# A change to a kernel

A Trainium2 kernel in raw Bass. Each change is traced through the code before it is run; then its result is given, and at the end why.

## The kernel

This version passes the check below. Parts that the changes do not touch are left out, as marked.

~~~python
import numpy as np
import concourse.bass as bass
from concourse import mybir
F32 = mybir.dt.float32
F32R = mybir.dt.float32r
I32 = mybir.dt.int32
ALU = mybir.AluOpType
ACT = mybir.ActivationFunctionType
AX_X = mybir.AxisListType.X
P = 128
BATCH, SEQ, DM = 4, 256, 512
TOK = BATCH * SEQ
TT = TOK // P
KM = DM // P
HALF = 512
D_IN, N_ST, K_CONV, RANK = 1024, 16, 4, 32
KI = D_IN // P
# ... lines 18 to 21 left out
HEADS, GROUPS, HD = 32, 8, 128
HPG = HEADS // GROUPS
QT = SEQ // P
# ... lines 25 to 29 left out
C_ID, C_COS, C_SIN = 0, P, P + SEQ
C_COSK, C_SINK, C_MASK, C_END = P + 2 * SEQ, P + 3 * SEQ, P + 4 * SEQ, 2 * P + 4 * SEQ
V_CW = 0
# ... lines 33 to 38 left out
KB = 1024
class Places:
    def __init__(self, nc, tag, start, end):
        self.nc, self.tag, self.at, self.end = nc, tag, start, end
    def __call__(self, name, shape, dt=F32):
# ... lines 44 to 48 left out
class Stretches:
    def __init__(self, nc, *stretches):
        self.places = [Places(nc, f"stretch{i}", a, b) for i, (a, b) in enumerate(stretches)]
    def __call__(self, name, shape, dt=F32):
        size = int(np.prod(shape[1:])) * 4
        for p in self.places:
            if p.at + size <= p.end:
                return p(name, shape, dt)
        raise ValueError(f"no room for {name}")
# ... lines 58 to 66 left out
def at_least(eng, sem, value):
    if isinstance(value, int) and value <= 0:
        return
    eng.wait_ge(sem, value)
def paired_steps(eng, n, step, head=3, tail=0):
# ... lines 72 to 86 left out
def cols(i, width):
    return bass.ds(i * width, width)
# ... lines 89 to 107 left out
def finish_phase(nc, tag, M, place, K, hidden=None, gate=None, w_raw=None, acc=None,
                 out_scale=None, last_out=None, norm_only=False, ahead=(), x_loads=(), halves=None, next_split=(), next_products=()):
    signals = Signals(nc)
    sem = lambda n: signals(f"{tag}_{n}")
# ... lines 112 to 132 left out
    small = place("small", [P, 2, 32])
    tmp = place("tmp", [P, DM])
    xn = [place(f"xn{i}", [P, DM]) for i in range(2)]
    ident = M.const[:, C_ID:C_ID + P]
    ps_y = [M.ps[:, 2 * i + 1, :] for i in range(2)]
# ... lines 138 to 391 left out
def widen_phase(nc, tag, M, place, F, kind, raw_dram, base_dram=None, hidden=None,
                x_conv=None, gate=None, scales=None, coeff=None, second=None, diff=None, raw=None, base=None, ahead=(), next_w=None, begun=None):
    signals = Signals(nc)
    sem = lambda n: signals(f"{tag}_{n}")
# ... lines 396 to 415 left out
        at, held = place.at, F * DM * 4
# ... lines 417 to 419 left out
        place.at = at + held
# ... lines 421 to 423 left out
        M.next_halves = [next_wh[:, k, :] for k in range(F)], [next_wl[:, k, :] for k in range(F)]
        M.next_range = at, at + held
# ... lines 426 to 430 left out
    ps = [[M.ps[:, 4 * s + 2 * a:4 * s + 2 * a + 2, :].rearrange("p a c -> p (a c)") for a in range(2)] for s in range(2)]
    with nc.Block() as block:
# ... lines 433 to 547 left out
        def _(dve):
# ... lines 549 to 551 left out
            def whole(f, s):
                at_least(dve, w_sign, f + 1)
                for a, lo, hi in ((0, 0, WC // 2), (1, WC // 2, WC), (2, WC, RC)):
                    src = full[s][:, lo:hi]
                    dst = second[0][:, bass.ds(f, 1), :].rearrange("p a c -> p (a c)") if a == 2 else src
                    ins = nc.vector.scalar_tensor_tensor(dst, src, coeff[:, a:a + 1], base[s][:, lo:hi], ALU.mult, ALU.add)
                ins.then_inc(w_full, 1)
            def step(f, s):
# ... lines 560 to 567 left out
                if kind == "ssm":
                    m = mid[s][:, :].rearrange("p (b t) -> p b t", b=BATCH)
                    src = ps[s][0].rearrange("p (b t) -> p b t", b=BATCH)
                    for j in range(1, K_CONV):
                        at_least(dve, tap, 4 * f + j)
                        nc.vector.scalar_tensor_tensor(m[:, :, j:SEQ], src[:, :, 0:SEQ - j],
                                                       M.vec[:, bass.ds(f * K_CONV + V_CW + K_CONV - 1 - j, 1)],
                                                       m[:, :, j:SEQ], ALU.mult, ALU.add).then_inc(tap, 1)
                else:
# ... lines 577 to 579 left out
                    nc.vector.scalar_tensor_tensor(hidden[:, bass.ds(f, 1), :].rearrange("p a c -> p (a c)"), ps[s][1],
                                                   sc, mid[s % len(mid)][:, :], ALU.mult, ALU.mult).then_inc(second_done, 1)
# ... lines 582 to 586 left out
            if kind != "ssm":
                dve.wait_ge(second_done, F)
# ... lines 589 to 606 stand in the diff
    bm_in, cm_in, raw_ready, squared, mean_ready, eps_added = (sem("bm_in"), sem("cm_in"), sem("raw_ready"), sem("squared"),
                                                               sem("mean_ready"), sem("eps_added"))
    rooted, inverse, normed, kept, stored = sem("rooted"), sem("inverse"), sem("normed"), sem("kept"), sem("bc_stored")
    a_exp, a_done, pad_zero, pre = sem("a_exp"), sem("a_done"), sem("pad_zero"), sem("pre")
# ... lines 611 to 617 stand in the diff
    log1p = M.scratch32
    ps_b = M.ps[:, 0:2, :].rearrange("p a (c q) -> p (a c) q", q=P)
    ps_x = M.ps[0:NX, 0:2, :].rearrange("p a c -> p (a c)")
    ps_m = M.ps[0:NX, 2:4, :].rearrange("p a c -> p (a c)")
    ps_dt = [M.ps[:, 4 + i, :] for i in range(4)]
    size_act_by = lambda i: sum(j <= i for j in SIZE_ACT)
    size_dve_by = lambda i: i + 1 - size_act_by(i)
    bias = lambda f: M.vec[:, V_BDT + f:V_BDT + f + 1]
# ... lines 626 to 700 stand in the diff
                nc.gpsimd.tensor_tensor(flat_x[:, cols(s, SEQ)], flat_x[:, cols(s, SEQ)], flat_gate[:, cols(s, SEQ)],
# ... lines 702 to 783 stand in the diff
                nc.scalar.activation(log_part(h, f), ps_dt[i % 4], ACT.Abs, bias=bias(f)).then_inc(size_act, 1)
            def decline(i):
                h, f = i // KI, i % KI
                if i in SIZE_ACT:
                    act.wait_ge(size_act, size_act_by(i))
                    nc.scalar.activation(log_part(h, f), log_part(h, f), ACT.Exp, scale=-1.0).then_inc(exped, 1)
# ... lines 790 to 796 left out
            for h in range(2):
                act.wait_ge(raw_ready, h + 1)
                nc.scalar.activation(sq[:, halves[h]], ps_x[:, halves[h]], ACT.Square).then_inc(squared, 1)
                nc.scalar.activation(raw[:, halves[h]], ps_x[:, halves[h]], ACT.Copy).then_inc(kept, 1)
# ... lines 801 to 805 left out
                decline(i - 1)
            decline(KI - 1)
# ... lines 808 to 814 stand in the diff
                decline(i)
            act.wait_ge(exped, PIECES)
            act.wait_ge(positive, PIECES)
            for i, f in enumerate(LOG_ORDER):
                at_least(act, dt_done, i - 1)
# ... lines 820 to 862 stand in the diff
                    dve.wait_ge(size_act, size_act_by(i))
                else:
                    dve.wait_ge(pre, i + 1)
                part = dt[:, 2 * h:2 * h + 2, f * SEQ:(f + 1) * SEQ]
                drawn = ps_dt[i % 4].rearrange("p (b t) -> p b t", t=SEQ)
                nc.vector.tensor_scalar(part, drawn, bias(f), 0.0, ALU.add, ALU.max).then_inc(positive, 1)
                if i not in SIZE_ACT:
                    dve.wait_ge(positive, i + 1)
                    nc.vector.scalar_tensor_tensor(log_part(h, f).rearrange("p (b t) -> p b t", t=SEQ), part, -2.0, drawn,
                                                   ALU.mult, ALU.add).then_inc(size_dve, 1)
            def mean_eps(h):
                dve.wait_ge(mean_ready, h + 1)
                nc.vector.tensor_scalar(sq[:, halves[h]], ps_m[:, halves[h]], RMS_EPS, None, ALU.add).then_inc(eps_added, 1)
# ... lines 876 to 883 left out
            nc.vector.tensor_scalar(M.vec[:, V_AL:V_D], M.vec[:, V_AL:V_D], -1.0, None, ALU.mult).then_inc(a_done, 1)
# ... lines 885 to 891 left out
            dve.wait_ge(positive, PIECES)
            for i, f in enumerate(LOG_ORDER):
                dve.wait_ge(logged, i + 1)
# ... lines 895 to 954 stand in the diff
            for h in range(2):
                for k in range(KI):
                    if h == 1 and k == 2:
                        mean(0)
                    mm = nc.tensor.matmul(ps_x[:, halves[h]], wx[:, k, :], x_conv[:, 2 * h:2 * h + 2, k * SEQ:(k + 1) * SEQ],
                                          start=(k == 0), stop=(k == KI - 1))
                mm.then_inc(raw_ready, 1)
            mean(1)
            pe.wait_ge(pad_zero, 1)
            for i in range(PIECES):
# ... lines 965 to 967 left out
                if i == KI + 1:
                    for t in range(TT):
                        mm = nc.tensor.transpose(ps_b[:, t, :], ssm[:, t * P:(t + 1) * P], ident)
                    mm.then_inc(b_flipped, 1)
# ... lines 972 to 975 left out
                nc.tensor.matmul(ps_dt[i % 4], wdt[:, f * P:(f + 1) * P], ssm[:, halves[h]], start=True, stop=True).then_inc(pre, 1)
            pe.wait_ge(b_kept, 1)
            flip(0, 0)
            pe.wait_ge(diag_first, QT)
# ... lines 980 to 987 stand in the diff
    sem = lambda n: signals(f"kv_{n}")
    R = ROPE_HALF
    NF, VC = 3 * KM, GROUPS * HD
    BUFS = 4
# ... lines 992 to 995 left out
    RING = 3
# ... lines 997 to 1002 left out
    rows, total, coeff_done = sem("diff_rows"), sem("diff_total"), sem("coeff_done")
# ... lines 1004 to 1007 left out
    table = lambda c: M.const[:, c:c + SEQ].rearrange("p (b t) -> p b t", b=1).broadcast_to((P, BATCH, SEQ))
    ps = [M.ps[:, 2 * s:2 * s + 2, :].rearrange("p a c -> p (a c)") for s in range(BUFS)]
# ... lines 1010 to 1015 left out
    with nc.Block() as block:
        @block.sync
        def _(sp):
            for it, (kind, i) in enumerate(items):
# ... lines 1020 to 1022 left out
                src, dst = (w_kv[:, i * KM * P:(i + 1) * KM * P], raw[it % RING][:, 0:KM * P]) if kind == "step" else (w_v[:, i, :], raw[it % RING][:, :])
# ... lines 1024 to 1159 left out
def attention_mlp_phase(nc, M, place, raw, wqh, wql, K, V, acc, wq, wo, w_mlp, b_mlp, hidden, down, mid,
                        mw_raw, mw_base, mwh, mwl, xn, down_halves):
    signals = Signals(nc)
    sem = lambda n: signals(f"att_{n}")
    U = GROUPS * BATCH
    SCALE = float(HD) ** -0.5
# ... lines 1166 to 1169 left out
    flipped, p_hi, p_lo, v_hi, v_lo, summed, o_hi, o_lo, o_prod, added = (
        sem("flipped"), sem("p_hi"), sem("p_lo"), sem("v_hi"), sem("v_lo"), sem("summed"), sem("o_hi"), sem("o_lo"),
        sem("o_prod"), sem("added"))
# ... lines 1173 to 1194 left out
    mx, nm, sums, inv = (place(n, [P, 8]) for n in ("mx", "nm", "sums", "inv"))
    small = place("ln", [P, TT, 22])
    ident = M.const[:, C_ID:C_ID + P]
    ps_q = M.ps[:, 0:2, :].rearrange("p a c -> p (a c)")
    s0 = M.ps[:, 2, :].rearrange("p (h k) -> p h k", h=HPG)
    s1 = M.ps[:, 3:5, :].rearrange("p a (h k) -> p (a h) k", k=SEQ)
    X = [M.ps[:, 5 + i, :] for i in range(3)]
    turned_p = [M.ps[:, 2 + i, :] for i in range(3)]
    ps_t = [M.ps[:, i % 2, :] for i in range(TT)]
    HALVES = ((0, 0, 2, 3), (1, 0, 4, 7), (0, 1, 5, 6), (1, 1, 2, 3))
# ... lines 1205 to 1231 left out
            def load(g):
                if not isinstance(g, int):
                    sp.wait_ge(wo_lo, g)
                    sp.dma_start(raw[:, :], wq[:, cols(g, KM * QC)]).then_inc(raw_in, 16)
                at_least(sp, wq_lo, g)
                sp.dma_start(raw[:, :], wo[:, cols(g, HPG * DM)]).then_inc(raw_in, 16)
# ... lines 1238 to 1352 left out
            def body(g, b):
                if more(g, b):
                    queries(*after(g, b))
                behind = (g, b - 1) if b > 0 else (g - 1, BATCH - 1)
                any_behind = b > 0 or not (isinstance(g, int) and g == 0)
                early = HPG if ending(g, b, BATCH - 1) else HPG // 2
                if any_behind:
                    output(*behind, 0)
                    output(*behind, 1, 0, early)
                flips(g, b)
                if any_behind and early < HPG:
                    output(*behind, 1, early)
                attend(g, b)
                if more(g, b):
                    scores(*after(g, b))
# ... lines 1368 to 1473 left out
            def body(g, b):
                v = g * BATCH + b
                if more(g, b):
                    turn(*after(g, b))
                if b == 2 and not (isinstance(g, int) and g == GROUPS - 1):
                    query_weights(g + 1)
                if ending(g, b, 1):
                    difference_sign(0)
                if ending(g, b, 2):
                    y_norm(0)
                    y_norm(1)
                    mlp_high(0)
                at_least(act, summed, v * 2)
                for i in range(3):
                    act.wait_ge(flipped, v * 3 + i + 1)
                    nc.scalar.activation(ph[:, i, :], turned_p[i], ACT.Copy).then_inc(p_hi, 1)
                if ending(g, b, BATCH - 1):
                    x_norm(0)
                    x_norm(1)
                at_least(act, o_prod, v * QT)
                for t, x in ((0, X[2]), (1, X[0])):
                    act.wait_ge(summed, v * 2 + t + 1)
                    nc.scalar.activation(oh[t], x, ACT.Copy).then_inc(o_hi, 1)
                    if ending(g, b, BATCH - 1) and t == 0:
                        y_norm(2)
                if more(g, b):
                    values_high(*after(g, b))
                if b == 0:
                    output_weights(g)
                if more(g, b):
                    exps(*after(g, b))
                if ending(g, b, 2):
                    difference_sign(1)
# ... lines 1507 to 1572 left out
            def body(g, b):
                if ending(g, b, 2):
                    y_scale(0)
                if more(g, b):
                    sine(*after(g, b))
                if b == 2 and not (isinstance(g, int) and g == GROUPS - 1):
                    pool.wait_ge(q_done, g * BATCH + b + 2)
                    query_weights(g + 1)
                if b == 0:
                    output_weights(g)
                if ending(g, b, 0):
                    difference(0)
                if ending(g, b, 2):
                    pool.wait_ge(q_done, U)
                    residual(0)
                    residual(1)
                    mlp_low(0)
                    difference(1)
# ... lines 1591 to 1697 left out
            def keep(f):
                dve.wait_ge(prod, 2 * f - 2)
                dve.wait_ge(gated, f - 1)
                nc.vector.scalar_tensor_tensor(hidden[:, f, :], ps_m[f % 2][1], 1.0, mid[:, :], ALU.mult, ALU.mult).then_inc(kept, 1)
# ... lines 1702 to 1705 left out
            def body(g, b):
                v = g * BATCH + b
                last = ending(g, b, BATCH - 1)
                behind = not (isinstance(v, int) and v == 0) and not last
                if more(g, b):
                    cosine(*after(g, b))
                if behind:
                    accumulate(v - 1, (b - 1) % BATCH, 0)
                for i in range(3):
                    dve.wait_ge(p_hi, v * 3 + i + 1)
                    nc.vector.tensor_tensor(pl[:, i, :], turned_p[i], f32(ph[:, i, :]), ALU.subtract).then_inc(p_lo, 1)
                if last:
                    x_shift(0)
                    y_moments_of(1)
                    whole(1)
                    y_shift(1)
                if more(g, b):
                    rotate(*after(g, b))
                if behind:
                    accumulate(v - 1, (b - 1) % BATCH, 1)
                for t, x in ((0, X[2]), (1, X[0])):
                    dve.wait_ge(o_hi, v * 2 + t + 1)
                    nc.vector.tensor_tensor(ol[t], x, f32(oh[t]), ALU.subtract).then_inc(o_lo, 1)
                if more(g, b):
                    values_low(*after(g, b))
                    maxima(*after(g, b))
                if ending(g, b, 1):
                    y_moments_of(0)
                    whole(0)
                    y_shift(0)
                if ending(g, b, 2):
                    whole_down(0)
                    for t in range(QT):
                        accumulate(v, b, t)
                if more(g, b):
                    probabilities(*after(g, b))
                if ending(g, b, 2):
                    x_moments_of(0)
# ... lines 1744 to 1790 left out
def program(nc, D, out, stop_after=None, taps=None):
    M = type("Memory", (), {})()
    M.ps = nc.alloc_psum_tensor("psum", [P, 8, HALF], F32)
    base = (nc.sbuf_base + 31) // 32 * 32
    end = nc.sbuf_usable_end // 32 * 32
    resident = Places(nc, "res", base, base + 6 * KB)
    M.const = resident("const", [P, C_END])
    M.ones = resident("ones", [P, P])
    M.half = resident("half", [P, 1])
    M.diff_sums = resident("diff_sums", [P, 3, N_SUMS])
    M.row_sums = resident("row_sums", [P, 3])
    M.coeff = resident("coeff", [P, 3])
    z = resident.at
    at = lambda tag, kb: Places(nc, tag, z + kb * KB, end)
    M.x = at("tok", 0)("x", [P, TT, DM])
    opnd = at("opnd", 16)
    M.xh, M.xl = opnd("xh", [P, KM, TOK], F32R), opnd("xl", [P, KM, TOK], F32R)
    M.scratch32 = at("scratch", 16)("s", [P, 8 * TOK])
    mamba = at("ssm", 48)
    x_conv = mamba("x_conv", [P, BATCH, KI * SEQ])
    gate = mamba("gate", [P, BATCH, KI * SEQ])
    dt = mamba("dt", [P, BATCH, KI * SEQ])
    M.vec = mamba("vec", [P, V_END])
    free = (mamba.at - z + KB - 1) // KB
    par = at("par", free)
# ... lines 1816 to 1825 stand in the diff
    sc = [gu("gate_s", [P, F0]), gu("up_s", [P, F0])]
    kv = Places(nc, "kvr", end - 12 * KB, end)
# ... lines 1828 to 1836 left out
    finish_phase(nc, "n0", M, at("n0", free), 0, norm_only=True,
                 x_loads=[(t, M.x[:, t:u, :], tokens[:, t:u, :]) for t, u in ((1, 2), (2, 4), (4, TT))],
                 ahead=step_weights(in_raw, D["w_in"], 2 * KM * P) + [(M.vec[:, :], D["vec"]), (M.const[:, P:], D["const"][:, P:])])
    if stop_after == "n0": return M
    widen_phase(nc, "in", M, ssm_in, KI, "ssm", D["w_in"], x_conv=x_conv, gate=gate, raw=in_raw,
# ... lines 1842 to 1848 stand in the diff
    hidden = mlp("hidden", [P, F0, TOK])
    down_at = mlp.at
    down = mlp("down", [P, F0, DM], I32)
    down_low = Places(nc, "down_low", down_at, mlp.at)("wl", [P, F0, DM], F32R)
    scale_row = mlp("down_s", [P, DM])
    mlp0 = mlp.at
# ... lines 1855 to 1861 stand in the diff
                 next_products=[(4 * i + 2 * a, i, part(mi_wh[i], a), part(mi_wl[i], a)) for i in range(2) for a in range(2)],
                 ahead=step_weights(gu_raw, D["w_gu"], 2 * KM * P) + [(sc[0][:, :], D["gate_s"]), (sc[1][:, :], D["up_s"]),
                                                                        (down[:, :, :], D["w_down"]),
# ... lines 1865 to 1882 left out
    K, V = att("k", [P, GROUPS, TOK]), att("v", [P, TT, GROUPS * HD])
    M.K, M.V, M.ch = K, V, ch
# ... lines 1885 to 1888 left out
    place = Stretches(nc, (z + 64 * KB, z + 80 * KB), (z + 144 * KB, z + 176 * KB), (query.at, end))
# ... lines 1890 to 1902 left out
    last = Stretches(nc, (z + 16 * KB, z + 48 * KB), (z + 82 * KB, z + 100 * KB), (z + 176 * KB, z + 196 * KB))
# ... lines 1904 to 1966 left out
    D = {n: nc.dram_tensor(f"in_{n}", v.shape, mybir.dt.from_np(v.dtype), kind="ExternalInput").ap() for n, v in arrays.items()}
    D["bc"] = nc.dram_tensor("bc_rows", (BATCH, 2 * N_ST, SEQ), F32).ap()
# ... lines 1969 to 1972 left out
~~~

## The check

Each version is built for the chip and then run in the instruction-level simulator with its race detector on. The run must end, and the outputs must be finite and agree with the reference within bounds. A version can fail by a data race, a semaphore race, a deadlock, NaN or inf, wrong values, a read of memory that it has not written, or a refusal by the build. The simulator fills memory that was never written with NaN and refuses most reads of bytes that still belong to an earlier tile.

## Change 1, to the kernel above

~~~diff
--- before.py
+++ after.py
@@ -589,18 +589,22 @@
             if diff is not None:
                 dve.wait_ge(next_lo, F)
     signals.close()
-def scan_phase(nc, M, place, par, x_conv, gate, dt, bc_dram, bm, cm, b_turned, diag, w_next, w_next_dram, wx, wdt, block_mean):
+def scan_phase(nc, M, place, par, x_conv, gate, dt, bc_dram, bm, cm, b_turned, diag, more_decay, w_next, w_next_dram, wx, wdt, block_mean):
     signals = Signals(nc)
     sem = lambda n: signals(f"scan_{n}")
-    NH, QUADS, NC = N_ST // 2, 4, 2
+    NC, PAIRS, SLOTS, OWN = 2, 7, 3, 2
+    NT = NC * PAIRS
+    OWN_AT = (1, 4)
+    BANK, DECAY = (0, 1, 2, 3, 0, 4, 2, 3, 1, 4, 0, 3, 2, 4), (0, 1, 2, 0, 1, 2, 0, 1, 2, 3, 0, 1, 2, 3)
     CW = NC * SEQ
     HW = 2 * CW
     TILES = BATCH * KI
     w_in = sem("next_weight_in")
-    b_in, c_in = [sem("b_in0"), sem("b_in1")], [sem("c_in0"), sem("c_in1")]
-    c_own_in = [sem("c_own_in0"), sem("c_own_in1")]
+    b_in, c_in = sem("b_in"), [sem(f"c_in{h}") for h in range(SLOTS)]
+    c_own_in = [sem(f"c_own_in{i}") for i in range(OWN)]
     heads_zero, u_ready, u_flipped, u_turned = sem("heads_zero"), sem("u_ready"), sem("u_flipped"), sem("u_turned")
     inflow_pool, inflow_pe, decayed, scanned = sem("inflow_pool"), sem("inflow_pe"), sem("decayed"), sem("scanned")
+    decayed_first, y_copied, y_back = sem("decayed_first"), sem("y_copied"), sem("y_back")
     weighted, weighted_pool = sem("weighted"), sem("weighted_pool")
     summed, summed_pool, finished, skip_ready = sem("summed"), sem("summed_pool"), sem("finished"), sem("skip_ready")
     gated = sem("gated")
@@ -611,7 +615,7 @@
     size_act, size_dve, positive, exped = sem("magnitude_act"), sem("magnitude_dve"), sem("positive"), sem("exped")
     logged, dt_done, b_flipped, b_kept, diag_first = (sem("logged"), sem("dt_done"), sem("b_flipped"), sem("b_kept"),
                                                       sem("diag_first"))
-    B_OWN = RANK + NH
+    B_OWN = RANK + NC
     PIECES, LOG_ORDER = 2 * KI, (6, 0, 1, 7, 2, 3, 4, 5)
     SIZE_ACT = tuple(range(KI)) + (KI + 2, KI + 5)
     raw, sq, ssm = par("raw", [NX, TOK]), par("sq", [NX, TOK]), par("ssm", [P, TOK])
@@ -626,75 +630,81 @@
     ps_log = [M.ps[:, 1 + 4 * i:3 + 4 * i, :].rearrange("p a c -> p (a c)") for i in range(2)]
     log_part = lambda h, f: log1p[:, f * TOK + h * HALF:f * TOK + (h + 1) * HALF]
     halves = [slice(h * HALF, (h + 1) * HALF) for h in range(2)]
-    diag_made = [sem("diag_made0"), sem("diag_made1")]
-    shared = [[M.scratch32[:, (2 * r + h) * HW:(2 * r + h + 1) * HW] for h in range(2)] for r in range(2)]
-    own = [M.scratch32[:, 4 * HW + i * CW:4 * HW + (i + 1) * CW] for i in range(QUADS)]
-    small = [M.scratch32[:, 6 * HW + i * SEQ:6 * HW + (i + 1) * SEQ] for i in range(6)]
-    u, xd, ut = small[0:2], small[2:4], small[4:6]
-    decay_shared = [M.ps[:, 1 + i, :] for i in range(2)]
-    decay_own = [M.scratch32[:, 7 * HW + CW:8 * HW], place("decay", [P, CW])[:, :]]
-    state = [M.ps[:, 3 + i, :] for i in range(QUADS)]
+    diag_made = sem("diag_made")
+    slot = [[M.scratch32[:, r * HW:(r + 1) * HW] for r in range(2)]] + [[M.scratch32[:, h * HW:(h + 1) * HW]] * 2 for h in (2, 3)]
+    own = [M.scratch32[:, 4 * HW + i * CW:4 * HW + (i + 1) * CW] for i in range(OWN)]
+    small = [M.scratch32[:, 6 * HW + i * SEQ:6 * HW + (i + 1) * SEQ] for i in range(7)]
+    u, ut, xd, y_kept = small[0:2], small[2:4], small[4:6], small[6]
+    decay_first = M.ps[:, 1, :]
+    decay = [M.scratch32[:, 5 * HW + i * CW:5 * HW + (i + 1) * CW] for i in range(2)] + [d[:, :] for d in more_decay]
+    state = [M.ps[:, b, :] for b in (3, 4, 2, 5, 6)]
     by_state = lambda ap: ap.rearrange("p (n t) -> p n t", t=SEQ)
     ident = M.const[:, C_ID:C_ID + P]
-    ps_y = [M.ps[:, 7 * i, 0:SEQ] for i in range(2)]
-    ps_u = [M.ps[:, 7 * i, SEQ:HALF] for i in range(2)]
+    ps_y = [M.ps[:, 7, i * SEQ:(i + 1) * SEQ] for i in range(2)]
+    ps_u, ps_back = M.ps[:, 0, 0:SEQ], M.ps[:, 0, SEQ:HALF]
     flat_x = x_conv[:, :, :].rearrange("p b c -> p (b c)")
     flat_dt = dt[:, :, :].rearrange("p b c -> p (b c)")
     flat_gate = gate[:, :, :].rearrange("p b c -> p (b c)")
-    quarter = lambda r, i: shared[r][i // 2][:, (i % 2) * CW:(i % 2 + 1) * CW]
+    half_slot = lambda r, x: slot[x // 2][r][:, (x % 2) * CW:(x % 2 + 1) * CW]
+    state_of = lambda r, p: state[BANK[r * PAIRS + p]]
+    decay_of = lambda r, p: decay[DECAY[r * PAIRS + p]]
+    slot_of = {0: 1, 2: 2, 3: 3, 5: 4, 6: 5}
+    PLACE = tuple(range(PAIRS))
+    STATES_OF = tuple(NC * slot_of[p] if p in slot_of else 4 * SLOTS + NC * OWN_AT.index(p) for p in range(PAIRS))
+    def last_use(table, s, r, p):
+        i = r * PAIRS + p
+        j = max(k for k in range(-len(table), i) if table[k] == table[i])
+        return s - r + j // PAIRS, j % PAIRS
+    def scans_by(s, p):
+        return s * (PAIRS + 1) + p + 2
     weights = lambda n, k: cm[:, n:n + k, :].rearrange("p n t -> p (n t)")
     def pairs(eng, body):
-        body(0, 0, False)
-        with eng.Fori(1, KI // 2 - 1) as j:
-            body(0, j, False)
-        body(0, KI // 2 - 1, True)
-        with eng.Fori(1, BATCH - 1) as b:
-            with eng.Fori(0, KI // 2 - 1) as j:
+        for b in range(BATCH):
+            if b == 0:
+                body(0, 0, False)
+            with eng.Fori(int(b == 0), KI // 2 - 1) as j:
                 body(b, j, False)
             body(b, KI // 2 - 1, True)
-        with eng.Fori(0, KI // 2 - 1) as j:
-            body(BATCH - 1, j, False)
-        body(BATCH - 1, KI // 2 - 1, True)
     def final(b, r, switch):
-        return switch and r == 1 and isinstance(b, int) and b == BATCH - 1
+        return switch and r == 1 and b == BATCH - 1
     with nc.Block() as block:
         @block.sync
         def _(sp):
-            def rows(b, dst, n):
-                return dst, bc_dram[bass.ds(b, 1), n:n + 4, :].broadcast_to((P, 4, SEQ))
+            def rows(b, dst, n, k):
+                return dst, bc_dram[b:b + 1, n:n + k, :].broadcast_to((P, k, SEQ))
             def load(b):
-                for h in range(2):
-                    sp.wait_ge(inflow_pool, b * 2 * KI - 1 + h)
-                    sp.dma_start(*rows(b, bm[:, 4 * h:4 * h + 4, :], 4 * h)).then_inc(b_in[h], 16)
-                for h in range(2):
-                    sp.wait_ge(weighted, b * KI * QUADS - 2 + 2 * h)
-                    sp.dma_start(*rows(b, cm[:, NH + 4 * h:NH + 4 * h + 4, :], N_ST + NH + 4 * h)).then_inc(c_own_in[h], 16)
-                    sp.wait_ge(weighted_pool, b * KI * 2 - 1 + h)
-                    sp.dma_start(*rows(b, cm[:, 4 * h:4 * h + 4, :], N_ST + 4 * h)).then_inc(c_in[h], 16)
+                sp.wait_ge(inflow_pool, b * KI)
+                sp.dma_start(*rows(b, bm[:, :, :], 0, NC)).then_inc(b_in, 16)
+                for h in range(SLOTS):
+                    sp.wait_ge(weighted_pool, b * KI * SLOTS - 2 + h)
+                    sp.dma_start(*rows(b, cm[:, 4 * h:4 * h + 4, :], N_ST + 4 * h, 4)).then_inc(c_in[h], 16)
+                    if h < OWN:
+                        sp.wait_ge(weighted, b * KI * OWN - 1 + h)
+                        n = 4 * SLOTS + NC * h
+                        sp.dma_start(*rows(b, cm[:, n:n + NC, :], N_ST + n, NC)).then_inc(c_own_in[h], 16)
             sp.wait_ge(normed, 2)
             for b in range(BATCH):
                 sp.dma_start(bc_dram[b, :, :], ssm[RANK:NX, b * SEQ:(b + 1) * SEQ]).then_inc(stored, 16)
             sp.wait_ge(stored, 16 * BATCH)
-            sp.dma_start(bm[:, :, :], bc_dram[0:1, 0:NH, :].broadcast_to((P, NH, SEQ))).then_inc(bm_in, 16)
+            sp.dma_start(bm[:, :, :], bc_dram[0:1, 0:NC, :].broadcast_to((P, NC, SEQ))).then_inc(bm_in, 16)
             sp.dma_start(cm[:, :, :], bc_dram[0:1, N_ST:2 * N_ST, :].broadcast_to((P, N_ST, SEQ))).then_inc(cm_in, 16)
-            sp.wait_ge(pre, PIECES)
-            sp.wait_ge(b_flipped, 1)
+            for b in range(1, BATCH):
+                load(b)
+            sp.wait_ge(scanned, (BATCH - 1) * KI * (PAIRS + 1))
+            sp.wait_ge(u_ready, (BATCH - 1) * KI + 1)
             sp.dma_start(w_next[:, :, :], w_next_dram).then_inc(w_in, 16)
-            with sp.Fori(1, BATCH) as b:
-                load(b)
             sp.wait_ge(w_in, 16)
         @block.gpsimd
         def _(pool):
             def drive(s, r):
-                at_least(pool, inflow_pool, s * 2 - 2)
                 at_least(pool, u_flipped, s - 1)
                 nc.gpsimd.tensor_tensor(u[r], flat_dt[:, cols(s, SEQ)], flat_x[:, cols(s, SEQ)], ALU.mult).then_inc(u_ready, 1)
-            def inflow(s, r, h, b):
-                at_least(pool, b_in[h], b * 16)
-                at_least(pool, summed_pool, s * 2 - 3 + h)
+            def inflow(s, r, b):
+                at_least(pool, b_in, b * 16)
+                at_least(pool, summed_pool, (s - 2) * SLOTS + 1)
                 pool.wait_ge(u_ready, s + 1)
-                nc.gpsimd.tensor_tensor(by_state(shared[r][h]), bm[:, 4 * h:4 * h + 4, :],
-                                        u[r].rearrange("p (a t) -> p a t", a=1).broadcast_to((P, 4, SEQ)),
+                nc.gpsimd.tensor_tensor(by_state(half_slot(r, 0)), bm[:, :, :],
+                                        u[r].rearrange("p (a t) -> p a t", a=1).broadcast_to((P, NC, SEQ)),
                                         ALU.mult).then_inc(inflow_pool, 1)
             def gating(s):
                 pool.wait_ge(finished, s + 1)
@@ -702,82 +712,96 @@
                                         ALU.mult).then_inc(gated, 1)
             def weigh(s, r, h, b):
                 at_least(pool, c_in[h], b * 16)
-                pool.wait_ge(scanned, s * 2 * QUADS + 4 * h + 3)
-                nc.gpsimd.tensor_tensor(shared[r][h], shared[r][h], weights(4 * h, 4), ALU.mult).then_inc(weighted_pool, 1)
+                pool.wait_ge(scanned, scans_by(s, (0, 3, 6)[h]))
+                nc.gpsimd.tensor_tensor(slot[h][r], slot[h][r], weights(4 * h, 4), ALU.mult).then_inc(weighted_pool, 1)
             def body(b, j, switch):
                 for r in range(2):
                     s = b * KI + j * 2 + r
                     nb = b + 1 if switch and r == 1 else b
+                    first = isinstance(s, int) and s == 0
                     last = final(b, r, switch)
+                    if not first:
+                        weigh(s - 1, 1 - r, 2, b - 1 if isinstance(s, int) and s % KI == 0 else b)
                     if not last:
                         drive(s + 1, 1 - r)
                     weigh(s, r, 0, b)
                     if not last:
-                        inflow(s + 1, 1 - r, 0, nb)
-                    if not (isinstance(s, int) and s == 0):
+                        inflow(s + 1, 1 - r, nb)
+                    weigh(s, r, 1, b)
+                    if not first:
                         gating(s - 1)
-                    weigh(s, r, 1, b)
-                    if not last:
-                        inflow(s + 1, 1 - r, 1, nb)
             pool.wait_ge(b_kept, 1)
             for t in range(QT):
-                nc.gpsimd.tensor_tensor(diag[:, t, :, :], ident.rearrange("p (a q) -> p a q", a=1).broadcast_to((P, NH, P)),
-                                        b_turned[:, t * NH:(t + 1) * NH].rearrange("p (n a) -> p n a", a=1).broadcast_to((P, NH, P)),
+                nc.gpsimd.tensor_tensor(diag[0][:, t, :, :], ident.rearrange("p (a q) -> p a q", a=1).broadcast_to((P, NT, P)),
+                                        b_turned[:, t * NT:(t + 1) * NT].rearrange("p (n a) -> p n a", a=1).broadcast_to((P, NT, P)),
                                         ALU.mult).then_inc(diag_first, 1)
             pool.wait_ge(dt_done, 2)
             drive(0, 0)
             pool.wait_ge(bm_in, 16)
-            inflow(0, 0, 0, 0)
-            pool.wait_ge(dt_done, 3)
-            inflow(0, 0, 1, 0)
+            inflow(0, 0, 0)
             pool.wait_ge(dt_done, KI)
             pool.wait_ge(cm_in, 16)
             pairs(pool, body)
+            weigh(TILES - 1, 1, 2, BATCH - 1)
             gating(TILES - 1)
             pool.wait_ge(gated, TILES)
         @block.scalar
         def _(act):
-            def finish(s, r):
-                act.wait_ge(summed_pool, s * 2 + 2)
-                nc.scalar.activation(flat_x[:, cols(s, SEQ)], ps_y[r], ACT.Copy).then_inc(finished, 1)
+            def keep(s, r):
+                act.wait_ge(summed_pool, (s + 1) * SLOTS)
+                at_least(act, y_back, s)
+                nc.scalar.activation(y_kept, ps_y[r], ACT.Copy).then_inc(y_copied, 1)
+            def finish(s):
+                act.wait_ge(y_back, s + 1)
+                nc.scalar.activation(flat_x[:, cols(s, SEQ)], ps_back, ACT.Copy).then_inc(finished, 1)
             def turn(s, r):
                 act.wait_ge(u_flipped, s + 1)
-                nc.scalar.activation(ut[r], ps_u[r], ACT.Copy).then_inc(u_turned, 1)
+                nc.scalar.activation(ut[r], ps_u, ACT.Copy).then_inc(u_turned, 1)
             def skip(s, r):
                 nc.scalar.activation(xd[r], flat_x[:, cols(s, SEQ)], ACT.Identity,
                                      scale=M.vec[:, bass.ds(s + V_D, 1)]).then_inc(skip_ready, 1)
-            def decays(s, bank, first):
+            def decays(s, bank, first, signal):
                 for n in range(NC):
                     ins = nc.scalar.activation(by_state(bank)[:, n, 1:SEQ], flat_dt[:, bass.ds(s * SEQ + 1, SEQ - 1)], ACT.Exp,
                                                scale=M.vec[:, bass.ds(s * N_ST + V_AL + first + n, 1)])
-                ins.then_inc(decayed, 1)
-            def diagonals(s, h, b):
-                act.wait_ge(inflow_pe, s * QUADS + 2 * h + 2)
-                for t in range(QT):
-                    for n in range(4):
-                        ins = nc.scalar.activation(diag[:, t, 4 * h + n, :], ident, ACT.Identity,
-                                                   scale=b_turned[:, bass.ds((b * QT + t) * NH + 4 * h + n, 1)])
-                ins.then_inc(diag_made[h], 1)
+                ins.then_inc(signal, 1)
+            def decay_start(s):
+                at_least(act, scanned, scans_by(s - 1, -1))
+                decays(s, decay_first, 0, decayed_first)
+            def decay_pair(s, r, p):
+                at_least(act, scanned, scans_by(*last_use(DECAY, s, r, p)))
+                decays(s, decay_of(r, p), STATES_OF[p], decayed)
+            def diagonals(b, p):
+                if not isinstance(p, int) or p < PAIRS:
+                    at_least(act, inflow_pe, (b - 1) * KI * PAIRS)
+                    for t in range(QT):
+                        for n in range(NC):
+                            ins = nc.scalar.activation(diag[b % 2][:, t, bass.ds(p * NC + n, 1), :].rearrange("p a q -> p (a q)"), ident,
+                                                       ACT.Identity, scale=b_turned[:, bass.ds((b * QT + t) * NT + p * NC + n, 1)])
+                    ins.then_inc(diag_made, 1)
             def body(b, j, switch):
                 for r in range(2):
                     s = b * KI + j * 2 + r
                     first = isinstance(s, int) and s == 0
                     last = final(b, r, switch)
-                    renew = switch and r == 1 and not last
-                    for i in range(QUADS):
-                        at_least(act, scanned, s * 2 * QUADS + 2 * i - 3)
-                        decays(s, decay_shared[i % 2], 2 * i)
-                        at_least(act, scanned, s * 2 * QUADS + 2 * i - 2)
-                        decays(s, decay_own[i % 2], NH + 2 * i)
-                        if i == 2 and renew:
-                            diagonals(s, 0, b + 1)
+                    decay_pair(s, r, 3)
+                    decay_pair(s, r, 4)
                     if not first:
-                        finish(s - 1, 1 - r)
+                        keep(s - 1, 1 - r)
                     if not last:
                         turn(s + 1, 1 - r)
+                    decay_pair(s, r, 5)
+                    decay_pair(s, r, 6)
+                    if not first:
+                        finish(s - 1)
+                    if not last:
+                        decay_start(s + 1)
                         skip(s + 1, 1 - r)
-                    if renew:
-                        diagonals(s, 1, b + 1)
+                    if b < BATCH - 1:
+                        diagonals(b + 1, j * 2 + r)
+                    if not last:
+                        for p in range(3):
+                            decay_pair(s + 1, 1 - r, p)
             def magnitude(i):
                 h, f = i // KI, i % KI
                 act.wait_ge(pre, i + 1)
@@ -808,7 +832,7 @@
             for i in range(KI, PIECES):
                 if i == KI + 2:
                     act.wait_ge(b_flipped, 1)
-                    nc.scalar.activation(b_turned[:, :].rearrange("p (i n) -> p i n", n=NH), ps_b[:, :, B_OWN:B_OWN + NH],
+                    nc.scalar.activation(b_turned[:, :].rearrange("p (i n) -> p i n", n=NT), ps_b[:, :, B_OWN:B_OWN + NT],
                                          ACT.Copy).then_inc(b_kept, 1)
                 if i + 1 in SIZE_ACT:
                     magnitude(i + 1)
@@ -820,43 +844,47 @@
                 nc.scalar.activation(ps_log[i % 2], log1p[:, f * TOK:(f + 1) * TOK], ACT.Ln, bias=1.0).then_inc(logged, 1)
             act.wait_ge(a_done, 1)
             act.wait_ge(b_kept, 1)
-            act.wait_ge(heads_zero, 4)
+            act.wait_ge(heads_zero, 5)
             skip(0, 0)
             turn(0, 0)
             act.wait_ge(dt_done, KI)
+            decay_start(0)
+            for p in range(3):
+                decay_pair(0, 0, p)
             pairs(act, body)
-            finish(TILES - 1, 1)
+            keep(TILES - 1, 1)
+            finish(TILES - 1)
         @block.vector
         def _(dve):
-            def recur_shared(s, r, i):
-                if i % 2 == 0:
-                    dve.wait_ge(inflow_pool, s * 2 + i // 2 + 1)
-                dve.wait_ge(decayed, s * 2 * QUADS + 2 * i + 1)
-                nc.vector.tensor_tensor_scan(quarter(r, i), decay_shared[i % 2], quarter(r, i), 0.0,
-                                             ALU.mult, ALU.add).then_inc(scanned, 1)
-            def recur_own(s, i):
-                dve.wait_ge(inflow_pe, s * QUADS + i + 1)
-                dve.wait_ge(decayed, s * 2 * QUADS + 2 * i + 2)
-                nc.vector.tensor_tensor_scan(state[i], decay_own[i % 2], state[i], 0.0,
-                                             ALU.mult, ALU.add).then_inc(scanned, 1)
+            def recur_first(s, r):
+                dve.wait_ge(inflow_pool, s + 1)
+                dve.wait_ge(decayed_first, s + 1)
+                nc.vector.tensor_tensor_scan(half_slot(r, 0), decay_first, half_slot(r, 0), 0.0, ALU.mult, ALU.add).then_inc(scanned, 1)
+            def recur(s, r, p):
+                dve.wait_ge(inflow_pe, s * PAIRS + p + 1)
+                dve.wait_ge(decayed, s * PAIRS + p + 1)
+                out = state_of(r, p)
+                if p in slot_of:
+                    h = slot_of[p] // 2
+                    at_least(dve, summed_pool, (s - (2 if h == 0 else 1)) * SLOTS + h + 1)
+                    out = half_slot(r, slot_of[p])
+                nc.vector.tensor_tensor_scan(out, decay_of(r, p), state_of(r, p), 0.0, ALU.mult, ALU.add).then_inc(scanned, 1)
             def weigh_ready(s, i, b):
-                at_least(dve, summed, s * QUADS + i - 3)
-                if i % 2 == 0:
-                    at_least(dve, c_own_in[i // 2], b * 16)
-            def weigh(s, i):
-                dve.wait_ge(scanned, s * 2 * QUADS + 2 * i + 2)
-                nc.vector.tensor_tensor(own[i], state[i], weights(NH + 2 * i, 2), ALU.mult).then_inc(weighted, 1)
+                at_least(dve, summed, (s - 1) * OWN + i + 1)
+                at_least(dve, c_own_in[i], b * 16)
+            def weigh(s, r, i):
+                dve.wait_ge(scanned, scans_by(s, OWN_AT[i]))
+                nc.vector.tensor_tensor(own[i], state_of(r, OWN_AT[i]), weights(4 * SLOTS + NC * i, NC), ALU.mult).then_inc(weighted, 1)
             def body(b, j, switch):
                 for r in range(2):
                     s = b * KI + j * 2 + r
-                    for i in range(QUADS):
-                        recur_shared(s, r, i)
-                        if i > 0:
-                            weigh(s, i - 1)
-                        elif not (isinstance(s, int) and s == 0):
-                            weigh(s - 1, QUADS - 1)
-                        weigh_ready(s, i, b)
-                        recur_own(s, i)
+                    recur_first(s, r)
+                    for p in range(PAIRS):
+                        if p - 1 in OWN_AT:
+                            weigh_ready(s, OWN_AT.index(p - 1), b)
+                        recur(s, r, p)
+                        if p - 1 in OWN_AT:
+                            weigh(s, r, OWN_AT.index(p - 1))
             def floor(i):
                 h, f = i // KI, i % KI
                 if i in SIZE_ACT:
@@ -895,60 +923,84 @@
                 part = dt[:, :, f * SEQ:(f + 1) * SEQ]
                 nc.vector.tensor_tensor(part, by_batch(ps_log[i % 2]), part, ALU.add).then_inc(dt_done, 1)
             dve.wait_ge(dt_done, KI)
-            for d in decay_shared + decay_own:
+            dve.wait_ge(cm_in, 16)
+            for d in [decay_first] + decay:
                 nc.vector.memset(by_state(d)[:, :, 0:1], 0.0).then_inc(heads_zero, 1)
-            dve.wait_ge(heads_zero, 4)
-            dve.wait_ge(cm_in, 16)
+            dve.wait_ge(heads_zero, 5)
             pairs(dve, body)
-            weigh(TILES - 1, QUADS - 1)
         @block.tensor
         def _(pe):
             def flip(s, r):
                 pe.wait_ge(u_ready, s + 1)
-                at_least(pe, finished, s - 1)
+                at_least(pe, u_turned, s)
                 for t in range(QT):
-                    mm = nc.tensor.transpose(ps_u[r][:, t * P:(t + 1) * P], u[r][:, t * P:(t + 1) * P], ident)
+                    mm = nc.tensor.transpose(ps_u[:, t * P:(t + 1) * P], u[r][:, t * P:(t + 1) * P], ident)
                 mm.then_inc(u_flipped, 1)
-            def inflow(s, r, i, b):
-                if i % 2 == 0:
-                    at_least(pe, diag_made[i // 2], b)
+            def inflow(s, r, p, b):
+                if p == 0:
+                    at_least(pe, diag_made, b * PAIRS)
                     pe.wait_ge(u_turned, s + 1)
-                at_least(pe, weighted, s * QUADS + i - 3)
+                s0, p0 = last_use(BANK, s, r, p)
+                if p0 in OWN_AT:
+                    at_least(pe, weighted, s0 * OWN + OWN_AT.index(p0) + 1)
+                else:
+                    at_least(pe, scanned, scans_by(s0, p0))
                 for t in range(QT):
-                    mm = nc.tensor.matmul(by_state(state[i])[:, :, t * P:(t + 1) * P], ut[r][:, t * P:(t + 1) * P],
-                                          diag[:, t, 2 * i:2 * i + 2, :], start=True, stop=True)
+                    mm = nc.tensor.matmul(by_state(state_of(r, p))[:, :, t * P:(t + 1) * P], ut[r][:, t * P:(t + 1) * P],
+                                          diag[b % 2][:, t, NC * PLACE[p]:NC * (PLACE[p] + 1), :], start=True, stop=True)
                 mm.then_inc(inflow_pe, 1)
-            def sums(r, part, stop=False):
-                for n in range(part.shape[1] // SEQ):
-                    mm = nc.tensor.matmul(ps_y[r], ident, part[:, n * SEQ:(n + 1) * SEQ], start=False,
-                                          stop=stop and (n + 1) * SEQ == part.shape[1])
+            def add(r, part, start=False, stop=False):
+                for t in range(QT):
+                    mm = nc.tensor.matmul(ps_y[r][:, t * P:(t + 1) * P], part[:, t * P:(t + 1) * P], ident,
+                                          start=start and t == 0, stop=stop and t == QT - 1, is_transpose=True)
                 return mm
-            def shared_sums(s, r, h):
-                pe.wait_ge(weighted_pool, s * 2 + h + 1)
-                sums(r, shared[r][h], stop=h == 1).then_inc(summed_pool, 1)
+            def begin(s, r):
+                pe.wait_ge(skip_ready, s + 1)
+                at_least(pe, y_copied, s - 1)
+                add(r, xd[r], start=True)
+            def slot_sums(s, r, h):
+                pe.wait_ge(weighted_pool, s * SLOTS + h + 1)
+                for n in range(2 * NC):
+                    mm = add(r, slot[h][r][:, n * SEQ:(n + 1) * SEQ], stop=h == SLOTS - 1 and n == 2 * NC - 1)
+                mm.then_inc(summed_pool, 1)
+            def own_sums(s, r, i):
+                pe.wait_ge(weighted, s * OWN + i + 1)
+                for n in range(NC):
+                    mm = add(r, own[i][:, n * SEQ:(n + 1) * SEQ])
+                mm.then_inc(summed, 1)
+            def back(s):
+                pe.wait_ge(y_copied, s + 1)
+                at_least(pe, finished, s)
+                for t in range(QT):
+                    mm = nc.tensor.transpose(ps_back[:, t * P:(t + 1) * P], y_kept[:, t * P:(t + 1) * P], ident)
+                mm.then_inc(y_back, 1)
             def body(b, j, switch):
                 for r in range(2):
                     s = b * KI + j * 2 + r
                     nb = b + 1 if switch and r == 1 else b
                     first = isinstance(s, int) and s == 0
                     last = final(b, r, switch)
-                    for i in range(QUADS):
-                        if i == 1 and not last:
-                            flip(s + 1, 1 - r)
-                        if i < 2:
-                            inflow(s, r, i + 2, b)
-                        elif not last:
-                            inflow(s + 1, 1 - r, i - 2, nb)
-                        if i == 0:
-                            if not first:
-                                shared_sums(s - 1, 1 - r, 1)
-                            at_least(pe, finished, s - 1)
-                            pe.wait_ge(skip_ready, s + 1)
-                            nc.tensor.matmul(ps_y[r], ident, xd[r], start=True, stop=False)
-                        pe.wait_ge(weighted, s * QUADS + i + 1)
-                        sums(r, own[i]).then_inc(summed, 1)
-                        if i == 2:
-                            shared_sums(s, r, 0)
+                    inflow(s, r, 3, b)
+                    if not first:
+                        own_sums(s - 1, 1 - r, 1)
+                    inflow(s, r, 4, b)
+                    if not first:
+                        slot_sums(s - 1, 1 - r, 2)
+                    begin(s, r)
+                    if not last:
+                        flip(s + 1, 1 - r)
+                    inflow(s, r, 5, b)
+                    if not first:
+                        back(s - 1)
+                    inflow(s, r, 6, b)
+                    slot_sums(s, r, 0)
+                    own_sums(s, r, 0)
+                    if not last:
+                        inflow(s + 1, 1 - r, 0, nb)
+                        inflow(s + 1, 1 - r, 1, nb)
+                    slot_sums(s, r, 1)
+                    if not last:
+                        inflow(s + 1, 1 - r, 2, nb)
             def mean(h):
                 pe.wait_ge(squared, h + 1)
                 nc.tensor.matmul(ps_m[:, halves[h]], block_mean[:, :], sq[:, halves[h]], start=True, stop=True).then_inc(mean_ready, 1)
@@ -980,8 +1032,11 @@
             inflow(0, 0, 0, 0)
             inflow(0, 0, 1, 0)
             pe.wait_ge(dt_done, KI)
+            inflow(0, 0, 2, 0)
             pairs(pe, body)
-            shared_sums(TILES - 1, 1, 1)
+            own_sums(TILES - 1, 1, 1)
+            slot_sums(TILES - 1, 1, 2)
+            back(TILES - 1)
     signals.close()
 def key_value_phase(nc, M, place, spare, raw, wh, wl, K, V, ch, cl, w_kv, w_v, wq_raw, wqh, wql, wq):
     signals = Signals(nc)
@@ -1816,10 +1871,12 @@
     wx, wdt, block_mean = par("wx", [P, KI, NX]), par("wdt", [P, D_IN]), par("block_mean", [NX, NX])
     ssm_in = at("in", free + 8)
     in_raw = [ssm_in(f"raw{i}", [P, 2 * KM * P]) for i in range(2)]
-    w_res = at("w_out", free)("w", [P, KI, DM])
+    w_res = at("w_out", 116)("w", [P, KI, DM])
     scan_places = at("scan", free + 19)
-    bm, cm = scan_places("bm", [P, N_ST // 2, SEQ]), scan_places("cm", [P, N_ST, SEQ])
-    b_turned, diag = scan_places("b_turned", [P, TT * N_ST // 2]), scan_places("diag", [P, QT, N_ST // 2, P])
+    bm, cm = scan_places("bm", [P, 2, SEQ]), scan_places("cm", [P, N_ST, SEQ])
+    b_turned = scan_places("b_turned", [P, TT * (N_ST - 2)])
+    diag = scan_places("diag", [P, QT, N_ST - 2, P]), at("diag_odd", free)("diag", [P, QT, N_ST - 2, P])
+    more_decay = [at("decays", free + 15 + 2 * i)(f"decay{i}", [P, HALF]) for i in range(2)]
     top = 190
     gu = at("gu", top)
     gu_raw = [gu(f"raw{i}", [P, 2 * KM * P], I32) for i in range(2)]
@@ -1842,7 +1899,7 @@
                 ahead=[(wx[:, :, :], D["w_x"]), (wdt[:, :], D["w_dt"]), (block_mean[:, :], D["block_mean"])])
     M.x_conv, M.gate, M.dt = x_conv, gate, dt
     if stop_after == "in": return M
-    scan_phase(nc, M, scan_places, par, x_conv, gate, dt, D["bc"], bm, cm, b_turned, diag, w_res, D["w_out"], wx, wdt, block_mean)
+    scan_phase(nc, M, scan_places, par, x_conv, gate, dt, D["bc"], bm, cm, b_turned, diag, more_decay, w_res, D["w_out"], wx, wdt, block_mean)
     if stop_after == "scan": return M
     tile_of = lambda a: (lambda t, s: a[:, t // QT, :].rearrange("p (d c) -> p d c", d=KI)[:, :, s * P:(s + 1) * P])
     mlp = at("mlp0", 48)
@@ -1855,7 +1912,7 @@
     wide = at("mi_w", top - 16)
     mi_wh, mi_wl = [[wide(f"{n}{i}", [P, 2, KM, P], F32R) for i in range(2)] for n in ("wh", "wl")]
     part = lambda w, a: (lambda k: w[:, a, k, :])
-    finish_phase(nc, "fa", M, Stretches(nc, (z + 80 * KB, down_at), (mlp0, z + free * KB), (z + (free + 16) * KB, z + (top - 16) * KB), (gu.at, end)), KI,
+    finish_phase(nc, "fa", M, Stretches(nc, (z + 80 * KB, down_at), (z + 132 * KB, z + (top - 16) * KB), (gu.at, end)), KI,
                  hidden=tile_of(x_conv), w_raw=w_res,
                  next_split=[(gu_raw[i][:, 0:2 * KM * P],) + tuple(w[i][:, :, :, :].rearrange("p a k o -> p (a k o)") for w in (mi_wh, mi_wl))
                              for i in range(2)],
~~~

### Trace

1. Hunks in order.
 - Scan head: NC=2, PAIRS=7, SLOTS=3, OWN=2. Tables `BANK`, `DECAY`, `OWN_AT`; new semaphores `decayed_first`, `y_copied`, `y_back`; single `b_in`.
 - `B_OWN = RANK + NC`, NT=14.
 - Buffers: `slot`, `own`, `small`, `decay` in scratch32. PSUM banks: 1 `decay_first`, 3/4/2/5/6 `state`, 7 both `ps_y`, 0 `ps_u` and `ps_back`. Index maps `slot_of`, `PLACE`, `STATES_OF`.
 - sync: loads per batch; `w_next` loaded late.
 - gpsimd: one half-slot inflow, three weighs per tile; the `inflow_pool` wait in `drive` goes.
 - scalar: `keep`, `finish`, `decay_pair`, spread `diagonals`.
 - vector: `recur_first`, `recur`, seven pairs; `cm_in` wait now before the memsets.
 - tensor: sums by transposes into `ps_y`, then `back`.
 - Places: `w_out` at 116, `diag_odd` at free, `more_decay` at free+15; the "fa" stretches merged.

2. Scratch32 is 8·TOK floats, 32 KiB, and HW is 1024 floats. Slots take 0 to 4 HW, `own` 4 to 5 HW, `decay[0:2]` 5 to 6 HW, and seven smalls 6 HW to 6 HW+1792. All fit. Does an early writer hit log data? `drive(0,0)` writes u[0] in slice f=6 and `inflow(0,0,0)` writes slice f=0, after `pool.wait_ge(dt_done, 2)`; LOG_ORDER begins 6, 0. The others follow `dt_done` = KI. Closed.

3. `diag_odd` is 2·14·128·4 = 14336 B at free, and `more_decay` covers free+15 to free+19, over the par buffers. Could a decay memset overwrite `ssm` during its store? The memset follows `dve.wait_ge(cm_in, 16)`, and sync issues that load after `sp.wait_ge(stored, 16 * BATCH)`. The scalar writes of `diag[1]` follow `act.wait_ge(heads_zero, 5)`, after those memsets. Matmul reads of `wdt` and `ssm` end before `dt_done` reaches KI through `positive`. Closed.

4. `w_res` at z+116..132 KiB lies in `dt` (z+112..144, 8 KiB per batch): batches 0, 1 and half of 2. The load waits `scanned` ≥ 3·8·8 = 192, so every scan and decay of tiles 0..23 is done, and `u_ready` ≥ 25, so tiles 0..24 are driven. Closed. The size of `mlp0` depends on F0, whose definition is left out.

5. Scan counts: `recur_first` brings `scanned` to 8s+1, and pair p to 8s+p+2, which equals `scans_by`. `last_use(DECAY, s, 0, 0)`: the last 0 in the table is index 10, so j=-4 and the result is (s-1, 3). For r=1, p=0 the value 1 was last at index 4, giving (s-1, 4). BANK index 5 (value 4) was last at index 13, giving (s-1, 6). All correct. First-trip waits go nonpositive and `at_least` skips them.

6. Does `drive(s+1)` overwrite u[1-r] while pool's `inflow(s-1)` reads it, now that its wait is gone? Pool issues `weigh(s-1, 1-r, 2)` just before, which waits for `scans_by(s-1, 6)`. Those scans follow `recur_first(s-1)`, which waited `inflow_pool` ≥ s. Closed by that chain.

7. `diagonals(b+1, j*2+r)`: j=0..2 gives p=0..5, and the switch body gives 6 and 7, with 7 skipped. That is seven increments per batch, matching `at_least(pe, diag_made, b * PAIRS)`. Reuse of `diag[b % 2]` waits `inflow_pe` ≥ (b-1)·56. Closed for ordering.

8. Accumulation in bank 7: `begin` sets start on t=0 only, which clears the bank's bits. The t=1 columns then overwrite, and later adds accumulate. The other half has had all its adds by then, since `own_sums(s-1,1)` and `slot_sums(s-1,2)` precede `begin(s)` on TensorE, whose writes land in issue order, as the Trainium skill's PSUM page states. Clearing bits keeps data. Sound, if a 4-byte transpose accumulates; that page denies it only for 1- and 2-byte ones.

9. Bank sharing: `begin(s)` waits `y_copied` ≥ s-1, so it may write bank 7 while `keep(s-1)` reads the other half. Likewise `back(s-1)` may write bank 0 beside `turn(s+1)` reading `ps_u`. No printed wait separates these pairs. The Trainium skill's PSUM page calls simultaneous access to one bank and quadrant a collision, so this is a timing-dependent exposure on disjoint columns. It stays open.

10. Which state does each pair compute? `STATES_OF` uses `slot_of` = {0:1, 2:2, 3:3, 5:4, 6:5} and OWN_AT (1, 4): p0→2, p1→12, p2→4, p3→6, p4→14, p5→8, p6→10. Decay reads `V_AL + first + n` with those numbers. C agrees: slot 1 low half (p2) meets cm row 4, slot 1 high half (p3) row 6, own 0 (p1) row 12, own 1 (p4) row 14. p0 in slot 0's high half meets row 2.

11. Which B does each pair take? `inflow` reads `diag[b % 2][:, t, NC * PLACE[p]:NC * (PLACE[p] + 1), :]` with `PLACE = tuple(range(PAIRS))`. Is the diag itself permuted? `b_turned` copies `ps_b[:, :, B_OWN:B_OWN + NT]` in order, so entry k is B state 2+k. Pool's build of `diag[0]` keeps that order, and `diagonals` puts entry p·NC+n at place p·NC+n. No permutation occurs.

12. So B states by pair are p0→2, p1→4, p2→6, p3→8, p4→10, p5→12, p6→14. Against step 10: only p0 agrees. p1 mixes B of states 4, 5 with decay and C of 12, 13; p2 takes B 6 against A and C 4; p6 takes B 14 against 10.

13. Could the host have stored B permuted? Before the change, own state NH+2i met diag entry 2i with B from RANK+NH, natural order throughout, and shared pairs were natural too. The `bc` rows feed p0 and C in that same order. No hunk alters the preparation, so the mismatch stands in every tile: twelve of sixteen states are driven by the wrong B.

14. Weighing: the B mismatch is certain on every schedule, finite, and reaches y of every tile, hence the output. The bank sharing of step 9 is only possible, and depends on overlap in time. Waits and counts otherwise close, so the run should end with finite numbers that disagree with the reference.

Verdict before the run: it gives wrong values (chance of passing: 4 in 100).

### Result

The version failed with a data race.

~~~text
PsumBankConflict: PSUM bank conflict (core 0): Activation READ(psum) and the earlier PE WRITE(psum) both use PSUM bank 7, partitions 0-31, and nothing orders them: the earlier instruction is PE instruction #522 and engine Activation is only synchronized with PE instructions through #520.
Prior Instruction I-5178 :  PE Matmult out=[dt.float32@psum_set+3968:[[4096, 128], [1, 128]]] in=[dt.float32@res_const_49_set:[[1280, 128], [1, 128]], dt.float32@scratch_s_58_set+7552:[[8192, 128], [1, 128]]] start_tensor_calc=False stop_tensor_calc=False is_transpose=True tile_size=(128, 128) tile_position=(0, 0) 
Current Instruction I-1774 : ACT Activation wait:S[scan_summed_pool]>=3 out=[dt.float32@scratch_s_58_set+7680:[[8192, 128], [1, 256]]] in=[dt.float32@psum_set+3584:[[4096, 128], [1, 256]], 0, 1, 0] func=ActivationFunctionType.Copy  update:S[scan_y_copied]++1
~~~

## Trying a fix

Step 9 found it: Activation's read is `keep`, released at `summed_pool` >= 3; PE #522 is a transpose of `begin(1)` in bank 7, which waits only for `y_copied` >= 0. Bank 0 needs the same ordering between `flip`/`back` and `finish`/`turn`. Every bank is taken, so waits must supply it. Step 12's B mismatch needs `PLACE` derived from `STATES_OF`. A further fault stands behind: `pairs` peels j = 0 only for b = 0. At tile 8, `s` is a loop value, so Pool's `weigh(s - 1, 1 - r, 2, ...)` waits for `c_in[2]` >= 16, while that load waits for `weighted_pool` >= 24, this weigh's own increment. Peeling j = 0 in each batch makes the printed `b - 1` case apply.

~~~diff
--- before.py
+++ after.py
@@ -650,6 +650,6 @@
     decay_of = lambda r, p: decay[DECAY[r * PAIRS + p]]
     slot_of = {0: 1, 2: 2, 3: 3, 5: 4, 6: 5}
-    PLACE = tuple(range(PAIRS))
     STATES_OF = tuple(NC * slot_of[p] if p in slot_of else 4 * SLOTS + NC * OWN_AT.index(p) for p in range(PAIRS))
+    PLACE = tuple(n // NC - 1 for n in STATES_OF)
     def last_use(table, s, r, p):
         i = r * PAIRS + p
@@ -661,7 +661,6 @@
     def pairs(eng, body):
         for b in range(BATCH):
-            if b == 0:
-                body(0, 0, False)
-            with eng.Fori(int(b == 0), KI // 2 - 1) as j:
+            body(b, 0, False)
+            with eng.Fori(1, KI // 2 - 1) as j:
                 body(b, j, False)
             body(b, KI // 2 - 1, True)
@@ -934,4 +933,5 @@
                 pe.wait_ge(u_ready, s + 1)
                 at_least(pe, u_turned, s)
+                at_least(pe, finished, s - 2)
                 for t in range(QT):
                     mm = nc.tensor.transpose(ps_u[:, t * P:(t + 1) * P], u[r][:, t * P:(t + 1) * P], ident)
@@ -957,5 +957,5 @@
             def begin(s, r):
                 pe.wait_ge(skip_ready, s + 1)
-                at_least(pe, y_copied, s - 1)
+                at_least(pe, y_copied, s)
                 add(r, xd[r], start=True)
             def slot_sums(s, r, h):
@@ -992,4 +992,6 @@
                     inflow(s, r, 5, b)
                     if not first:
+                        if not last:
+                            pe.wait_ge(u_turned, s + 2)
                         back(s - 1)
                     inflow(s, r, 6, b)
~~~

`begin(s)` now follows `keep(s-1)`, `back(s-1)` follows `turn(s+1)`, and `flip(s+1)` follows `finish(s-2)`. Each awaited Activation step needs only PE work issued earlier, so no cycle appears. `PLACE` becomes 0, 5, 1, 2, 6, 3, 4, and each batch's first tiles use integer indices. The remaining risks are the accumulating 4-byte transposes, which the first run barely reached, and placements whose sizes rest on left-out lines. A pass is more likely than not. Chance of passing: 77 in 100.

The patched version passed the check.

The patched version passes, so the bank 7 race is gone and no later fault stops it; it was not run on a chip. No run tests a hunk alone. `begin(1)` "waits only for `y_copied` >= 0" is false: it also waits for `skip_ready` >= 2, which does not order `keep(0)`. The `finished` wait added to `flip` was not needed: `begin(s)`, which TensorE issues just before `flip(s + 1)`, waits for `skip(s)`, and Activation issues `skip(s)` after `finish(s - 2)`. In bank 0 only `back(s - 1)` beside `turn(s + 1)` lacked an order. The patch cures the fault but gives up the overlap of `begin(s)` with `keep(s-1)`, so the second half of `ps_y` is unnecessary.

## Why change 1 failed

The deciding rule comes from the message: two engines in one PSUM bank and the same partitions conflict when nothing orders them, even on disjoint columns. Before the change `ps_y` alternated between banks 0 and 7, each shared with the `ps_u` of the same parity. `finished` >= s - 1 in `begin`'s place and in `flip` ordered the next writes to a bank after the last `finish` that read it.

Two more rules stand behind, neither tested alone. A wait must not need an increment that follows it: the load for `c_in[2]` and Pool's slot 2 `weigh` of tile 7 each wait for the other. And B, decay and C of a pair must name the same states.

A chip would be harmed when the two accesses overlap: the Trainium skill's page "PSUM — Partial Sum Buffer" reports that a TensorE write beside a ScalarE read in one bank and quadrant raises `PSUM_COLLISION`, with wrong data read, disjoint columns included.

The trace in hindsight. Step 9 had the exact pair, `begin(s)` and `keep(s-1)`, but called it "a timing-dependent exposure", and step 14 ranked it below the B mismatch. The race detector judges missing order, not overlap, and tile 1 reaches it before any output is compared.

Steps 10 to 12 hold by the code: `PLACE = tuple(range(PAIRS))` gives twelve states the wrong B. Step 13 reaches the right conclusion, but its sentence that the `bc` rows feed p0 is false: through `bm` they feed the pair of `recur_first`, states 0 and 1, while p0, states 2 and 3, takes its B from `diag`. That fault was not run alone; the patched version derives `PLACE` from `STATES_OF`.

Step 14's "Waits and counts otherwise close" is false. At s = 8, `isinstance(s, int)` fails, so slot 2's `weigh` of tile 7 waits for `c_in[2]` of batch 1, whose load waits for `weighted_pool` >= 24, and only 23 increments precede that `weigh`. This deadlock was not run alone either; the patched version peels j = 0 in every batch.

Step 4 misplaced part of `w_res`: it takes the upper half of batch 0, all of batch 1 and half of batch 2.

To carry over. When a change puts two PSUM regions in one bank on the same partitions, check that any two accesses to that bank by different engines are ordered, one way or the other, whichever columns they use, and rank a missing order as certain for a race detector, ahead of wrong values.
